# A change to a kernel

A Trainium2 kernel in Tile for eight cores. Each change is traced through the code before it is run; then its result is given, and at the end why.

## The inputs

From the reference program:

~~~python
kernel_name = 'mk_flamingo_gated_d1_seqx_r4_3a1bd9'
~~~

The reference program's inputs, by name, type and shape, before any split over the cores:

~~~text
x: bfloat16 [16, 256, 256]
ctx_1024: bfloat16 [16, 77, 256]
g_xattn: bfloat16 [1]
g_ffn: bfloat16 [1]
L0_xattn_gamma_media: bfloat16 [256]
L0_xattn_beta_media: bfloat16 [256]
L0_xattn_gamma_lat: bfloat16 [256]
L0_xattn_beta_lat: bfloat16 [256]
L0_xattn_Wq: bfloat16 [256, 1024]
L0_xattn_bq: bfloat16 [1024]
L0_xattn_Wkv: bfloat16 [256, 2048]
L0_xattn_bkv: bfloat16 [2048]
L0_xattn_Wo: bfloat16 [1024, 256]
L0_xattn_bo: bfloat16 [256]
L0_ffn_router_weight: bfloat16 [8, 256]
L0_ffn_correction_bias: bfloat16 [8]
L0_ffn_w_gate: bfloat16 [8, 256, 128]
L0_ffn_w_up: bfloat16 [8, 256, 128]
L0_ffn_w_down: bfloat16 [8, 128, 256]
L0_ffn_sw_gate: bfloat16 [256, 128]
L0_ffn_sw_up: bfloat16 [256, 128]
L0_ffn_sw_down: bfloat16 [128, 256]
~~~

## The kernel

This version passes the check below.

~~~python
import concourse.bass as bass
from concourse import mybir
from concourse.masks import make_identity
from concourse.libnrt import PhysicalAddress, get_dma_mask_from_physical, logical_to_physical_core_id
BF = mybir.dt.bfloat16
F32 = mybir.dt.float32
U32 = mybir.dt.uint32
ALU = mybir.AluOpType
ACTF = mybir.ActivationFunctionType
AX = mybir.AxisListType
ENG = mybir.EngineType
EPS = 1e-5
SCALE = 128.0 ** -0.5
NL = 77
NK = 333
KW = (128, 128, 77)
def input_shard_spec():
    return {
        "x": (("core_a", "core_b", "hbm"), None, None),
        "ctx_1024": (("core_a", "core_b", "hbm"), None, None),
    }
def kernel(tc, ins, outs):
    nc = tc.nc
    out = outs[0]
    p = "L0_xattn_"
    f = "L0_ffn_"
    with tc.sbuf_pool(name="const", bufs=1) as cp, tc.sbuf_pool(name="work", bufs=2) as wp, \
            tc.psum_pool(name="pA", bufs=2) as pA, tc.psum_pool(name="pP", bufs=3) as pP, \
            tc.psum_pool(name="pO", bufs=1) as pO, \
            tc.manual_schedule(engines={ENG.PE, ENG.Activation, ENG.DVE, ENG.SP}):
        xt = [cp.tile([128, 2, 256], BF, name=f"xt{b}") for b in range(2)]
        ct = cp.tile([NL, 2, 256], BF, name="ct")
        xv = ins["x"].rearrange("b (t p) d -> b p t d", p=128)
        RA = cp.tile([8, 128], BF, name="RA")
        RB = cp.tile([24, 128], BF, name="RB")
        wq = [cp.tile([128, 2, 512], BF, name=f"wq{i}") for i in range(2)]
        wk = [cp.tile([128, 2, 512], BF, name=f"wk{i}") for i in range(2)]
        wv = cp.tile([128, 2, 1024], BF, name="wv")
        wo = cp.tile([128, 8, 256], BF, name="wo")
        bo = cp.tile([128, 256], BF, name="bo")
        g2 = cp.tile([128, 2], BF, name="g2")
        rw = cp.tile([8, 256], BF, name="rw")
        cb = cp.tile([128, 8], BF, name="cb")
        wg = cp.tile([128, 8, 2, 128], BF, name="wg")
        wu = cp.tile([128, 8, 2, 128], BF, name="wu")
        wd = cp.tile([128, 8, 256], BF, name="wd")
        wgs = cp.tile([128, 1, 2, 128], BF, name="wgs")
        wus = cp.tile([128, 1, 2, 128], BF, name="wus")
        wds = cp.tile([128, 1, 256], BF, name="wds")
        wqv = ins[p + "Wq"].rearrange("(c p) n -> p c n", p=128)
        wkvv = ins[p + "Wkv"].rearrange("(c p) n -> p c n", p=128)
        def rows(n):
            return ins[p + n].rearrange("(r c) -> r c", c=128)
        S = nc.sync.dma_start
        A = nc.scalar.dma_start
        S(out=xt[0][:], in_=xv[0])
        A(out=ct[:], in_=ins["ctx_1024"].rearrange("b p d -> p b d"))
        S(out=RA[4:6, :], in_=rows("gamma_lat"))
        A(out=RA[6:8, :], in_=rows("beta_lat"))
        S(out=RA[0:2, :], in_=rows("gamma_media"))
        A(out=RA[2:4, :], in_=rows("beta_media"))
        S(out=xt[1][:], in_=xv[1])
        S(out=wk[0][:], in_=wkvv[:, :, 0:512])
        A(out=RB[0:8, :], in_=rows("bq"))
        S(out=wq[0][:], in_=wqv[:, :, 0:512])
        A(out=RB[8:24, :], in_=rows("bkv"))
        S(out=wv[:], in_=wkvv[:, :, 1024:2048])
        S(out=wk[1][:], in_=wkvv[:, :, 512:1024])
        S(out=wq[1][:], in_=wqv[:, :, 512:1024])
        late = {
            0: [(wo[:], ins[p + "Wo"].rearrange("(h p) d -> p h d", p=128))],
            1: [(g2[:, 0:1], ins["g_xattn"][:].partition_broadcast(128)),
                (g2[:, 1:2], ins["g_ffn"][:].partition_broadcast(128)),
                (bo[:], ins[p + "bo"][:].partition_broadcast(128)),
                (rw[:], ins[f + "router_weight"][:]),
                (cb[:], ins[f + "correction_bias"][:].partition_broadcast(128))],
            3: [(wg[:], ins[f + "w_gate"].rearrange("e (p c) i -> p e c i", c=2))],
            5: [(wu[:], ins[f + "w_up"].rearrange("e (p c) i -> p e c i", c=2))],
            7: [(wd[:], ins[f + "w_down"].rearrange("e i d -> i e d"))],
            8: [(wgs[:, 0], ins[f + "sw_gate"].rearrange("(p c) i -> p c i", c=2)),
                (wus[:, 0], ins[f + "sw_up"].rearrange("(p c) i -> p c i", c=2)),
                (wds[:, 0], ins[f + "sw_down"][:])],
        }
        ident = cp.tile([128, 128], BF, name="ident")
        mh = cp.tile([128, 4], F32, name="mh")
        nc.gpsimd.memset(mh[:], -0.5)
        make_identity(nc, ident[:])
        io8 = cp.tile([128, 8], F32, name="io8")
        nc.gpsimd.iota(io8[:], pattern=[[1, 8]], base=0, channel_multiplier=0,
                       allow_small_or_imprecise_dtypes=True)
        zz = cp.tile([128, 512], BF, name="zz")
        nc.vector.memset(zz[:], 0.0)
        pw = pA.tile([128, 2, 512], F32, name="pw", tag="A")
        for i in range(10):
            nc.tensor.matmul(pw[:, i % 2], lhsT=zz[:, 0:128], rhs=zz[:], start=True, stop=True)
        warm = cp.tile([128, 4], F32, name="warm")
        nc.scalar.activation(warm[:], zz[:, 0:4], ACTF.Sqrt)
        kvT = [[cp.tile([128, NK], BF, name=f"kvT{b}_{c}") for c in range(2)] for b in range(2)]
        cvA = cp.tile([128, 8], F32, name="cvA")
        cvB = cp.tile([128, 24], F32, name="cvB")
        bqs = cp.tile([128, 8], F32, name="bqs")
        bvb = cp.tile([128, 8], BF, name="bvb")
        def stats(srcs, ns):
            k = len(srcs)
            st = wp.tile([128, k, 6], F32, name="st", tag=f"st{k}")
            mv = wp.tile([128, k, 2], F32, name="mv", tag=f"mv{k}")
            for i, (s_, n) in enumerate(zip(srcs, ns)):
                nc.vector.bn_stats(st[:n, i], s_)
                nc.vector.bn_aggr(mv[:n, i], st[:n, i])
            return mv
        lnst = {}
        def ln_stats(b, fast=False):
            mv = stats([xt[b][:, 0], xt[b][:, 1]], [128, 128])
            mvc = stats([ct[:, b]], [NL])
            rs = wp.tile([128, 3], F32, name="rs", tag="rs")
            nc.vector.tensor_scalar(rs[:, 0:2], mv[:, :, 1], 1.0 + EPS, EPS * EPS, op0=ALU.mult, op1=ALU.add)
            nc.vector.tensor_scalar(rs[:, 2:3], mh[:, 2:3], 0.0, 1.0, op0=ALU.mult, op1=ALU.add)
            nc.vector.tensor_scalar(rs[:NL, 2:3], mvc[:NL, 0, 1:2], EPS, None, op0=ALU.add)
            if fast:
                nc.scalar.activation(rs[:], rs[:], ACTF.Sqrt)
                nc.scalar.activation(warm[:], mh[:], ACTF.Exp)
                nc.vector.reciprocal(rs[:], rs[:])
            else:
                nc.gpsimd.tensor_tensor(rs[:], rs[:], mh[:, 0:3], op=ALU.pow)
            lnst[b] = (mv, mvc, rs)
        def ln_norm(b):
            mv, mvc, rs = lnst[b]
            xls = []
            for i in range(2):
                xl = wp.tile([128, 256], BF, name="xl", tag="xl")
                nc.vector.tensor_scalar(xl[:], xt[b][:, i], mv[:, i, 0:1], rs[:, i:i + 1],
                                        op0=ALU.subtract, op1=ALU.mult)
                xls.append(xl)
            cl = wp.tile([NL, 256], BF, name="cl", tag="cl")
            nc.vector.tensor_scalar(cl[:], ct[:, b], mvc[:NL, 0, 0:1], rs[:NL, 2:3],
                                    op0=ALU.subtract, op1=ALU.mult)
            lnst["x", b] = (xls, cl)
        def ln_tr(b):
            xls, cl = lnst["x", b]
            pts = [pP.tile([128, NK], BF, name=f"ptx{c}", tag="P") for c in range(2)]
            for i in range(2):
                for c in range(2):
                    nc.tensor.transpose(pts[c][:, i * 128:(i + 1) * 128], xls[i][:, c * 128:(c + 1) * 128], ident[:])
            for c in range(2):
                nc.tensor.transpose(pts[c][:, 256:NK], cl[:, c * 128:(c + 1) * 128], ident[0:NL, 0:NL])
            for o, n_, lo in ((0, 256, 4), (256, NL, 0)):
                nc.scalar.activation(kvT[b][0][:, o:o + n_], pts[0][:, o:o + n_], ACTF.Identity,
                                     bias=cvA[:, lo + 2:lo + 3], scale=cvA[:, lo:lo + 1])
                nc.vector.tensor_scalar(kvT[b][1][:, o:o + n_], pts[1][:, o:o + n_], cvA[:, lo + 1:lo + 2],
                                        cvA[:, lo + 3:lo + 4], op0=ALU.mult, op1=ALU.add)
        ln_stats(0, True)
        pr = pP.tile([128, 8], BF, name="pr", tag="P")
        nc.tensor.transpose(pr[:], RA[:], ident[0:8, 0:8])
        nc.vector.tensor_copy(cvA[:], pr[:])
        ln_norm(0)
        ln_tr(0)
        pr = pP.tile([128, 24], BF, name="prb", tag="P")
        nc.tensor.transpose(pr[:], RB[:], ident[0:24, 0:24])
        nc.vector.tensor_copy(cvB[:], pr[:])
        nc.vector.tensor_scalar(bqs[:], cvB[:, 0:8], SCALE, None, op0=ALU.mult)
        qT = [cp.tile([128, 256], BF, name=f"qT{i}") for i in range(16)]
        kT = [cp.tile([128, NK], BF, name=f"kT{i}") for i in range(16)]
        v = [[cp.tile([128, 1024], BF, name=f"v{b}_{k}") for k in range(3)] for b in range(2)]
        def proj_k(i):
            b, h = divmod(i, 8)
            w, o = wk[h // 4], (h % 4) * 128
            ps = pP.tile([128, NK], F32, name="psk", tag="P")
            for c in range(2):
                nc.tensor.matmul(ps[:], lhsT=w[:, c, o:o + 128], rhs=kvT[b][c][:], start=(c == 0), stop=(c == 1))
            nc.vector.tensor_copy(kT[i][:], ps[:])
        def proj_q(i):
            b, h = divmod(i, 8)
            w, o = wq[h // 4], (h % 4) * 128
            ps = pP.tile([128, 256], F32, name="psq", tag="P")
            for c in range(2):
                nc.tensor.matmul(ps[:], lhsT=w[:, c, o:o + 128], rhs=kvT[b][c][:, 0:256],
                                 start=(c == 0), stop=(c == 1))
            nc.scalar.activation(qT[i][:], ps[:], ACTF.Identity, bias=bqs[:, h:h + 1], scale=SCALE)
        def proj_v(b, k, n, dve):
            n_ = KW[k]
            ps = pP.tile([128, 512], F32, name="psv", tag="P")
            for c in range(2):
                nc.tensor.matmul(ps[:n_], lhsT=kvT[b][c][:, k * 128:k * 128 + n_],
                                 rhs=wv[:, c, n * 512:(n + 1) * 512], start=(c == 0), stop=(c == 1))
            (nc.vector.tensor_copy if dve else nc.scalar.copy)(v[b][k][:n_, n * 512:(n + 1) * 512], ps[:n_])
        oT = [cp.tile([128, 256], BF, name=f"oT{i}") for i in range(16)]
        P4 = [cp.tile([128, 2, 384], BF, name=f"P{i}") for i in range(4)]
        aT4 = [cp.tile([128, 6, 128], BF, name=f"aT{i}") for i in range(4)]
        for t_ in P4:
            nc.gpsimd.memset(t_[:, :, NK:384], 0.0)
        sims, nms = {}, {}
        def sim(i):
            ps = pA.tile([128, 2, 512], F32, name="pss", tag="A")
            for qt in range(2):
                nc.tensor.matmul(ps[:, qt, 0:NK], lhsT=qT[i][:, qt * 128:(qt + 1) * 128], rhs=kT[i][:],
                                 start=True, stop=True)
            nm = wp.tile([128, 2], F32, name="nm", tag="nm", bufs=4)
            nc.vector.tensor_reduce(nm[:], ps[:, :, 0:NK], axis=AX.X, op=ALU.max, negate=True)
            sims[i], nms[i] = ps, nm
        sums = {}
        def expo(i):
            ps, nm, P = sims[i], nms[i], P4[i % 4]
            sm = wp.tile([128, 2], F32, name="sm", tag="sm", bufs=4)
            for qt in range(2):
                nc.scalar.activation(P[:, qt, 0:NK], ps[:, qt, 0:NK], ACTF.Exp, bias=nm[:, qt:qt + 1],
                                     accum_out=sm[:, qt:qt + 1])
            sums[i] = sm
        def trans(i):
            P, sm = P4[i % 4], sums[i]
            rc = wp.tile([128, 2], F32, name="rc", tag="rc", bufs=4)
            nc.vector.reciprocal(rc[:], sm[:])
            for qt in range(2):
                nc.vector.tensor_scalar(P[:, qt, 0:NK], P[:, qt, 0:NK], rc[:, qt:qt + 1], None, op0=ALU.mult)
            if i == 15:
                return
            nc.sync.dma_start_transpose(out=aT4[i % 4][:], in_=P[:].rearrange("p a k -> p (a k)"))
        def trans_pe(i):
            P = P4[i % 4]
            pt = pP.tile([128, 6, 128], BF, name="ptp", tag="P")
            for qt in range(2):
                for k in range(3):
                    nc.tensor.transpose(pt[:, qt * 3 + k], P[:, qt, k * 128:(k + 1) * 128], ident[:])
            nc.vector.tensor_copy(aT4[i % 4][:], pt[:])
        def av(i):
            b, h = divmod(i, 8)
            aT = aT4[i % 4][:].rearrange("p (a k) q -> p k a q", a=2)
            po = pO.tile([128, 256], F32, name="po", tag="O")
            for k in range(3):
                n_ = KW[k]
                nc.tensor.matmul(po[:].rearrange("p (a q) -> p a q", a=2), lhsT=v[b][k][:n_, h * 128:(h + 1) * 128],
                                 rhs=aT[:n_, k], start=(k == 0), stop=(k == 2))
            nc.scalar.copy(oT[i][:], po[:])
        tg = cp.tile([128, 2], F32, name="tg")
        rwT = cp.tile([128, 2, 8], BF, name="rwT")
        cbf = cp.tile([128, 8], F32, name="cbf")
        bot = cp.tile([128, 256], F32, name="bot")
        xb = [cp.tile([128, 2, 256], F32, name=f"xb{b}") for b in range(2)]
        x2 = [cp.tile([128, 2, 256], F32, name=f"x2{b}") for b in range(2)]
        ob = [cp.tile([128, 512], BF, name=f"ob{b}") for b in range(2)]
        every = [cp.tile([128, 8, n_], BF, name=f"every{g}") for g, n_ in enumerate((512, 256, 256))]
        M = {}
        def prep():
            nc.scalar.activation(tg[:], g2[:], ACTF.Tanh)
            nc.gpsimd.tensor_copy(cbf[:], cb[:])
            nc.gpsimd.tensor_copy(bvb[:], cvB[:, 16:24])
            pr2 = pP.tile([128, 2, 8], BF, name="pr2", tag="P")
            rwv = rw[:].rearrange("e (p c) -> e c p", c=2)
            for c in range(2):
                nc.tensor.transpose(pr2[:, c, :], rwv[:, c, :], ident[0:8, 0:8])
            nc.vector.tensor_copy(rwT[:], pr2[:])
        def fold_bias():
            pbv = pP.tile([128, 256], F32, name="pbv", tag="P")
            for h in range(8):
                nc.tensor.matmul(pbv[:], lhsT=bvb[:, h:h + 1].to_broadcast([128, 128]), rhs=wo[:, h, :],
                                 start=(h == 0), stop=(h == 7))
            nc.vector.tensor_tensor(bot[:], pbv[:], bo[:], op=ALU.add)
            nc.gpsimd.tensor_scalar(bot[:], bot[:], tg[:, 0:1], None, op0=ALU.mult)
            for b in range(2):
                for t in range(2):
                    nc.gpsimd.tensor_tensor(xb[b][:, t], xt[b][:, t], bot[:], op=ALU.add)
        def mid_wo(b, t, hs=range(8)):
            if 0 in hs:
                M["wo", b, t] = pP.tile([128, 256], F32, name="pwo", tag="P")
            po = M["wo", b, t]
            for h in hs:
                nc.tensor.matmul(po[:], lhsT=oT[b * 8 + h][:, t * 128:(t + 1) * 128], rhs=wo[:, h, :],
                                 start=(h == 0), stop=(h == 7))
            if 7 in hs:
                nc.vector.scalar_tensor_tensor(x2[b][:, t], po[:], tg[:, 0:1], xb[b][:, t],
                                               op0=ALU.mult, op1=ALU.add)
        def mid_stats(b):
            mv = stats([x2[b][:, 0], x2[b][:, 1]], [128, 128])
            rs = wp.tile([128, 3], F32, name="rs2", tag="rs")
            nc.vector.tensor_scalar(rs[:, 0:2], mv[:, :, 1], EPS, None, op0=ALU.add)
            nc.gpsimd.tensor_tensor(rs[:, 0:2], rs[:, 0:2], mh[:, 0:2], op=ALU.pow)
            M["s", b] = (mv, rs)
        def mid_norm(b):
            mv, rs = M["s", b]
            xls = []
            for i in range(2):
                xl = wp.tile([128, 256], BF, name="xl2", tag="xl")
                nc.vector.tensor_scalar(xl[:], x2[b][:, i], mv[:, i, 0:1], rs[:, i:i + 1],
                                        op0=ALU.subtract, op1=ALU.mult)
                xls.append(xl)
            M["xl", b] = xls
        def mid_tr(b):
            pt = pP.tile([128, 2, 256], BF, name="pt2", tag="P")
            for i in range(2):
                xlv = M["xl", b][i][:].rearrange("t (p c) -> t c p", c=2)
                for c in range(2):
                    nc.tensor.transpose(pt[:, c, i * 128:(i + 1) * 128], xlv[:, c, :], ident[:])
            xnT = wp.tile([128, 2, 256], BF, name="xnT", tag="xnT")
            nc.vector.tensor_copy(xnT[:], pt[:])
            M["xnT", b] = xnT
        def mid_logits(b):
            xnT = M["xnT", b]
            pl = pP.tile([128, 2, 8], F32, name="pl", tag="P")
            for t in range(2):
                for c in range(2):
                    nc.tensor.matmul(pl[:, t, :], lhsT=xnT[:, c, t * 128:(t + 1) * 128], rhs=rwT[:, c, :],
                                     start=(c == 0), stop=(c == 1))
            sg = wp.tile([128, 2, 8], F32, name="sg", tag="sg")
            nc.scalar.activation(sg[:], pl[:], ACTF.Tanh, scale=0.5)
            g = nc.vector
            g.tensor_scalar(sg[:], sg[:], 0.5, 0.5, op0=ALU.mult, op1=ALU.add)
            sc = wp.tile([128, 2, 8], F32, name="sc", tag="sc")
            g.tensor_tensor(sc[:], sg[:], cbf[:].unsqueeze(1).to_broadcast([128, 2, 8]), op=ALU.add)
            s4 = sc[:].rearrange("p t (g a c) -> p (t g) a c", g=2, a=2)
            mx = wp.tile([128, 4, 2], F32, name="mx", tag="mx")
            mn = wp.tile([128, 4, 2], F32, name="mn", tag="mn")
            g.tensor_tensor(mx[:], s4[:, :, :, 0], s4[:, :, :, 1], op=ALU.max)
            g.tensor_tensor(mn[:], s4[:, :, :, 0], s4[:, :, :, 1], op=ALU.min)
            t1 = wp.tile([128, 4], F32, name="t1", tag="t1")
            t2 = wp.tile([128, 4], F32, name="t2", tag="t2")
            t3 = wp.tile([128, 4], F32, name="t3", tag="t3")
            g.tensor_tensor(t1[:], mx[:, :, 0], mx[:, :, 1], op=ALU.max)
            g.tensor_tensor(t2[:], mx[:, :, 0], mx[:, :, 1], op=ALU.min)
            g.tensor_tensor(t3[:], mn[:, :, 0], mn[:, :, 1], op=ALU.max)
            g.tensor_tensor(t2[:], t2[:], t3[:], op=ALU.max)
            g.tensor_tensor(t1[:], t1[:], t2[:], op=ALU.add)
            gs = t1[:].rearrange("p (t g) -> p t g", g=2)
            gm = wp.tile([128, 2, 2], F32, name="gm", tag="gm")
            g.tensor_tensor(gm[:, :, 0], gs[:, :, 0], gs[:, :, 1], op=ALU.is_ge)
            g.tensor_tensor(gm[:, :, 1], gs[:, :, 0], gs[:, :, 1], op=ALU.is_lt)
            mk = wp.tile([128, 2, 8], F32, name="mk", tag="mk")
            g.tensor_tensor(mk[:].rearrange("p t (g e) -> p t g e", g=2),
                            sc[:].rearrange("p t (g e) -> p t g e", g=2),
                            gm[:].unsqueeze(3).to_broadcast([128, 2, 2, 4]), op=ALU.mult)
            M["mk", b] = (mk, sg)
        def mid_topk(b):
            mk, sg = M["mk", b]
            m8 = wp.tile([128, 2, 8], F32, name="m8", tag="m8")
            i8 = wp.tile([128, 2, 8], U32, name="i8", tag="i8")
            for t in range(2):
                nc.vector.max(m8[:, t], mk[:, t])
            for t in range(2):
                nc.vector.max_index(i8[:, t], m8[:, t], mk[:, t])
            oh = wp.tile([128, 2, 8], F32, name="oh", tag="oh")
            oh2 = wp.tile([128, 2, 8], F32, name="oh2", tag="oh2")
            iob = io8[:].unsqueeze(1).to_broadcast([128, 2, 8])
            nc.vector.tensor_tensor(oh[:], iob, i8[:, :, 0:1].to_broadcast([128, 2, 8]), op=ALU.is_equal)
            nc.vector.tensor_tensor(oh2[:], iob, i8[:, :, 1:2].to_broadcast([128, 2, 8]), op=ALU.is_equal)
            nc.vector.tensor_tensor(oh[:], oh[:], oh2[:], op=ALU.add)
            nc.vector.tensor_tensor(oh[:], oh[:], sg[:], op=ALU.mult)
            ws = wp.tile([128, 2], F32, name="ws", tag="ws")
            nc.vector.tensor_reduce(ws[:], oh[:], axis=AX.X, op=ALU.add)
            nc.vector.tensor_scalar(ws[:], ws[:], 1e-20, None, op0=ALU.add)
            nc.vector.reciprocal(ws[:], ws[:])
            cm = wp.tile([128, 2, 8], BF, name="cm", tag="cm")
            nc.vector.tensor_tensor(cm[:], oh[:], ws[:].unsqueeze(2).to_broadcast([128, 2, 8]), op=ALU.mult)
            M["cm", b] = cm
        def mid_comb(b):
            cm = M["cm", b]
            cB = wp.tile([128, 8, 256], BF, name="cB", tag="cB")
            for e0 in range(0, 8, 2):
                pc = pP.tile([128, 2, 256], F32, name="pc", tag="P")
                for j in range(2):
                    for t in range(2):
                        nc.tensor.matmul(pc[:, j, t * 128:(t + 1) * 128],
                                         lhsT=cm[:, t, e0 + j:e0 + j + 1].to_broadcast([128, 128]),
                                         rhs=ident[:], start=True, stop=True)
                nc.scalar.copy(cB[:, e0:e0 + 2], pc[:])
            M["cB", b] = cB
        def up(b, e0):
            xnT = M["xnT", b]
            sh = e0 == 8
            ne = 1 if sh else 2
            pg = pA.tile([128, 2, 2, 256], F32, name="pg", tag="A")
            for k, w in enumerate((wgs, wus) if sh else (wg, wu)):
                for j in range(ne):
                    for c in range(2):
                        nc.tensor.matmul(pg[:, k, j], lhsT=w[:, j if sh else e0 + j, c, :], rhs=xnT[:, c, :],
                                         start=(c == 0), stop=(c == 1))
            s = wp.tile([128, 2, 256], BF, name="s", tag="s")
            nc.scalar.activation(s[:, 0:ne], pg[:, 0, 0:ne], ACTF.Silu)
            su = wp.tile([128, 2, 256], BF, name="su", tag="su", bufs=6)
            nc.vector.tensor_tensor(su[:, 0:ne], s[:, 0:ne], pg[:, 1, 0:ne], op=ALU.mult)
            M["su", b, e0] = su
        def comb(b, e0):
            if e0 == 8:
                M["hs", b, 8] = M["su", b, 8]
                return
            hs = wp.tile([128, 2, 256], BF, name="hs", tag="hs", bufs=5)
            nc.vector.tensor_tensor(hs[:], M["su", b, e0][:], M["cB", b][:, e0:e0 + 2], op=ALU.mult)
            M["hs", b, e0] = hs
        def down(b, e0, ts=(0, 1)):
            if ("py", b) not in M:
                M["py", b] = [(pO, pP)[t].tile([128, 256], F32, name=f"py{t}", tag="OP"[t]) for t in range(2)]
            hs = M["hs", b, e0]
            ne = 1 if e0 == 8 else 2
            for t in ts:
                for j in range(ne):
                    nc.tensor.matmul(M["py", b][t][:], lhsT=hs[:, j, t * 128:(t + 1) * 128],
                                     rhs=wds[:, 0, :] if e0 == 8 else wd[:, e0 + j, :],
                                     start=(e0 == 8), stop=(e0 == 6 and j == 1))
        def final(b, t):
            nc.vector.scalar_tensor_tensor(ob[b][:, t * 256:(t + 1) * 256], M["py", b][t][:], tg[:, 1:2],
                                           x2[b][:, t], op0=ALU.mult, op1=ALU.add)
        ov = out.rearrange("(r b) (t p) d -> b p r t d", r=8, p=128)
        pieces = [(0, 0, 2), (1, 0, 1), (1, 1, 1)]
        def gather(g, cc):
            b, t0, nt = pieces[g]
            ev = every[g]
            recv = cc.sems[g]
            mine = ob[b][:, t0 * 256:(t0 + nt) * 256]
            for arm in tc.SwitchCoreId([ENG.Pool, ENG.SP], n=256):
                rank = arm.logical % 8
                first = arm.logical - rank
                def phys(r):
                    return logical_to_physical_core_id((first + r) % 128, arm.node_id_4, trn_type="TRN2")
                if rank:
                    dst = PhysicalAddress.from_phys(phys(0))
                    cc.remote_dma(ev[:, rank], mine, remote_sem=recv, pid=dst.pnc, routing_id=dst.rid,
                                  dma_engine_mask=get_dma_mask_from_physical(phys(rank), phys(0)))
                else:
                    if g == 0:
                        cc.wait_entry_barrier(synchronizes=[ev[:]])
                    n = sum(get_dma_mask_from_physical(phys(r), phys(0)).bit_count() for r in range(1, 8))
                    nc.sync.dma_start(out=ov[b, :, 0, t0:t0 + nt], in_=mine.rearrange("p (t d) -> p t d", t=nt))
                    cc.wait_inc(recv, n, acquire=[ev[:]])
                    for t in range(nt):
                        nc.sync.dma_start(out=ov[b, :, 1:8, t0 + t], in_=ev[:, 1:8, t * 256:(t + 1) * 256])
        proj_k(0)
        proj_q(0)
        proj_k(1)
        proj_q(1)
        sim(0)
        proj_k(2)
        proj_q(2)
        sim(1)
        extra = {
            0: [lambda: ln_stats(1)],
            1: [lambda: ln_norm(1)],
            2: [lambda: ln_tr(1)],
            4: [prep],
            6: [fold_bias],
            10: [lambda: mid_wo(0, 0)],
            11: [lambda: mid_wo(0, 1), lambda: mid_stats(0)],
            12: [lambda: mid_norm(0)],
            13: [lambda: mid_tr(0)],
            14: [lambda: mid_logits(0)],
            15: [lambda: mid_topk(0)],
        }
        for i in range(16):
            expo(i)
            if i + 3 < 16:
                proj_k(i + 3)
                proj_q(i + 3)
            if i < 12:
                m, k = divmod(i, 3)
                proj_v(m // 2, k, m % 2, i % 2 == 1)
            if i >= 2:
                av(i - 2)
            trans(i)
            if i + 2 < 16:
                sim(i + 2)
            for o_, i_ in late.get(i, ()):
                S(out=o_, in_=i_)
            for fn in extra.get(i, ()):
                fn()
        with tc.collective(replica_groups=[list(range(8))], shared_outs=[e[:] for e in every], sems=3) as cc:
            nc.scalar.activation(warm[:], mh[:], ACTF.Silu)
            up(0, 8)
            mid_wo(1, 0, range(6))
            mid_wo(1, 1, range(6))
            trans_pe(15)
            av(14)
            up(0, 0)
            mid_wo(1, 0, [6])
            mid_wo(1, 1, [6])
            av(15)
            mid_comb(0)
            mid_wo(1, 0, [7])
            mid_wo(1, 1, [7])
            mid_stats(1)
            up(0, 2)
            comb(0, 8)
            comb(0, 0)
            down(0, 8)
            down(0, 0)
            mid_norm(1)
            comb(0, 2)
            up(0, 4)
            mid_tr(1)
            down(0, 2)
            mid_logits(1)
            comb(0, 4)
            up(0, 6)
            down(0, 4)
            mid_topk(1)
            comb(0, 6)
            up(1, 8)
            down(0, 6)
            up(1, 0)
            mid_comb(1)
            final(0, 0)
            final(0, 1)
            gather(0, cc)
            comb(1, 8)
            comb(1, 0)
            up(1, 2)
            down(1, 8)
            comb(1, 2)
            up(1, 4)
            down(1, 0)
            comb(1, 4)
            up(1, 6)
            down(1, 2)
            down(1, 4)
            comb(1, 6)
            down(1, 6, (0,))
            final(1, 0)
            gather(1, cc)
            down(1, 6, (1,))
            final(1, 1)
            gather(2, cc)
~~~

## The check

Each version is built for the chip and then run in the instruction-level simulator with its race detector on. The run must end, and the outputs must be finite and agree with the reference within bounds. A version can fail by a data race, a semaphore race, a deadlock, NaN or inf, wrong values, a read of memory that it has not written, or a refusal by the build. The simulator fills memory that was never written with NaN and refuses most reads of bytes that still belong to an earlier tile. Tile gives a tile its slot at its first write; tiles of one tag take their slots in the order in which the code first writes them, while other ready work may be reordered; a deadlock over slots is found when the kernel is built. The race detector takes semaphore waits and drains, with what follows from them, as order. Queue order serves between TensorE's matmuls and transposes, except in the row-tile case below; on another engine it does not order a compute instruction's write after an earlier compute instruction's read, whatever the distance. It also counts as data races, when nothing orders them, two engines on one PSUM bank and 32-partition quadrant, reads included; two matmuls from different row tiles of one tiling mode into one bank and quadrant; and two Pool instructions in which different Q7 cores both read or both write the same 16 partitions, the cores being counted from each operand's start partition. A wait on an engine's compute instruction covers its earlier compute instructions. Most reads of SBUF or PSUM bytes last written under another tensor's name are refused, padding included.

## Change 1, to the kernel above

~~~diff
--- before.py
+++ after.py
@@ -123,16 +123,16 @@
             else:
                 nc.gpsimd.tensor_tensor(rs[:], rs[:], mh[:, 0:3], op=ALU.pow)
             lnst[b] = (mv, mvc, rs)
-        def ln_norm(b):
+        def ln_norm(b, eng):
             mv, mvc, rs = lnst[b]
             xls = []
             for i in range(2):
                 xl = wp.tile([128, 256], BF, name="xl", tag="xl")
-                nc.vector.tensor_scalar(xl[:], xt[b][:, i], mv[:, i, 0:1], rs[:, i:i + 1],
-                                        op0=ALU.subtract, op1=ALU.mult)
+                eng.tensor_scalar(xl[:], xt[b][:, i], mv[:, i, 0:1], rs[:, i:i + 1],
+                                  op0=ALU.subtract, op1=ALU.mult)
                 xls.append(xl)
             cl = wp.tile([NL, 256], BF, name="cl", tag="cl")
-            nc.vector.tensor_scalar(cl[:], ct[:, b], mvc[:NL, 0, 0:1], rs[:NL, 2:3],
+            eng.tensor_scalar(cl[:], ct[:, b], mvc[:NL, 0, 0:1], rs[:NL, 2:3],
                                     op0=ALU.subtract, op1=ALU.mult)
             lnst["x", b] = (xls, cl)
         def ln_tr(b):
@@ -152,7 +152,7 @@
         pr = pP.tile([128, 8], BF, name="pr", tag="P")
         nc.tensor.transpose(pr[:], RA[:], ident[0:8, 0:8])
         nc.vector.tensor_copy(cvA[:], pr[:])
-        ln_norm(0)
+        ln_norm(0, nc.vector)
         ln_tr(0)
         pr = pP.tile([128, 24], BF, name="prb", tag="P")
         nc.tensor.transpose(pr[:], RB[:], ident[0:24, 0:24])
@@ -183,12 +183,19 @@
                 nc.tensor.matmul(ps[:n_], lhsT=kvT[b][c][:, k * 128:k * 128 + n_],
                                  rhs=wv[:, c, n * 512:(n + 1) * 512], start=(c == 0), stop=(c == 1))
             (nc.vector.tensor_copy if dve else nc.scalar.copy)(v[b][k][:n_, n * 512:(n + 1) * 512], ps[:n_])
-        oT = [cp.tile([128, 256], BF, name=f"oT{i}") for i in range(16)]
+        dq = []
+        def dstep(n=1):
+            for _ in range(min(n, len(dq))):
+                dq.pop(0)()
+        GR = ((0, 4), (4, 4), (8, 4), (12, 2), (14, 2))
+        gof = {g0 + j: (g, j) for g, (g0, n_) in enumerate(GR) for j in range(n_)}
+        oG = [cp.tile([128, 2, n_ * 128], BF, name=f"oG{g}") for g, (_, n_) in enumerate(GR)]
+        oT = [cp.tile([128, 2 * n_, 128], BF, name=f"oT{g}") for g, (_, n_) in enumerate(GR)]
         P4 = [cp.tile([128, 2, 384], BF, name=f"P{i}") for i in range(4)]
         aT4 = [cp.tile([128, 6, 128], BF, name=f"aT{i}") for i in range(4)]
         for t_ in P4:
             nc.gpsimd.memset(t_[:, :, NK:384], 0.0)
-        sims, nms = {}, {}
+        sims, nms, sums = {}, {}, {}
         def sim(i):
             ps = pA.tile([128, 2, 512], F32, name="pss", tag="A")
             for qt in range(2):
@@ -196,24 +203,17 @@
                                  start=True, stop=True)
             nm = wp.tile([128, 2], F32, name="nm", tag="nm", bufs=4)
             nc.vector.tensor_reduce(nm[:], ps[:, :, 0:NK], axis=AX.X, op=ALU.max, negate=True)
+            dstep()
             sims[i], nms[i] = ps, nm
-        sums = {}
         def expo(i):
             ps, nm, P = sims[i], nms[i], P4[i % 4]
-            sm = wp.tile([128, 2], F32, name="sm", tag="sm", bufs=4)
+            sm = wp.tile([128, 2], F32, name="sm", tag="sm", bufs=6)
             for qt in range(2):
                 nc.scalar.activation(P[:, qt, 0:NK], ps[:, qt, 0:NK], ACTF.Exp, bias=nm[:, qt:qt + 1],
                                      accum_out=sm[:, qt:qt + 1])
             sums[i] = sm
-        def trans(i):
-            P, sm = P4[i % 4], sums[i]
-            rc = wp.tile([128, 2], F32, name="rc", tag="rc", bufs=4)
-            nc.vector.reciprocal(rc[:], sm[:])
-            for qt in range(2):
-                nc.vector.tensor_scalar(P[:, qt, 0:NK], P[:, qt, 0:NK], rc[:, qt:qt + 1], None, op0=ALU.mult)
-            if i == 15:
-                return
-            nc.sync.dma_start_transpose(out=aT4[i % 4][:], in_=P[:].rearrange("p a k -> p (a k)"))
+            if i < 15:
+                nc.sync.dma_start_transpose(out=aT4[i % 4][:], in_=P[:].rearrange("p a k -> p (a k)"))
         def trans_pe(i):
             P = P4[i % 4]
             pt = pP.tile([128, 6, 128], BF, name="ptp", tag="P")
@@ -223,16 +223,29 @@
             nc.vector.tensor_copy(aT4[i % 4][:], pt[:])
         def av(i):
             b, h = divmod(i, 8)
-            aT = aT4[i % 4][:].rearrange("p (a k) q -> p k a q", a=2)
-            po = pO.tile([128, 256], F32, name="po", tag="O")
-            for k in range(3):
-                n_ = KW[k]
-                nc.tensor.matmul(po[:].rearrange("p (a q) -> p a q", a=2), lhsT=v[b][k][:n_, h * 128:(h + 1) * 128],
-                                 rhs=aT[:n_, k], start=(k == 0), stop=(k == 2))
-            nc.scalar.copy(oT[i][:], po[:])
+            g, j = gof[i]
+            aT = aT4[i % 4]
+            rc = wp.tile([128, 2], F32, name="rc", tag="rc", bufs=4)
+            nc.vector.reciprocal(rc[:], sums[i][:])
+            po = pO.tile([128, 2, 128], F32, name="po", tag="O")
+            for qt in range(2):
+                for k in range(3):
+                    n_ = KW[k]
+                    nc.tensor.matmul(po[:, qt], lhsT=aT[:n_, qt * 3 + k, :], rhs=v[b][k][:n_, h * 128:(h + 1) * 128],
+                                     start=(k == 0), stop=(k == 2))
+            nc.vector.tensor_tensor(oG[g][:, :, j * 128:(j + 1) * 128], po[:],
+                                    rc[:].unsqueeze(2).to_broadcast([128, 2, 128]), op=ALU.mult)
+            dstep()
+            if j == GR[g][1] - 1 and g < 4:
+                nc.sync.dma_start_transpose(out=oT[g][:], in_=oG[g][:].rearrange("p a k -> p (a k)"))
+        def o_tr():
+            pt = pP.tile([128, 4, 128], BF, name="pto", tag="P")
+            for a_ in range(4):
+                nc.tensor.transpose(pt[:, a_], oG[4][:, a_ // 2, (a_ % 2) * 128:(a_ % 2 + 1) * 128], ident[:])
+            nc.vector.tensor_copy(oT[4][:], pt[:])
         tg = cp.tile([128, 2], F32, name="tg")
         rwT = cp.tile([128, 2, 8], BF, name="rwT")
-        cbf = cp.tile([128, 8], F32, name="cbf")
+        cb5 = cp.tile([128, 8], F32, name="cb5")
         bot = cp.tile([128, 256], F32, name="bot")
         xb = [cp.tile([128, 2, 256], F32, name=f"xb{b}") for b in range(2)]
         x2 = [cp.tile([128, 2, 256], F32, name=f"x2{b}") for b in range(2)]
@@ -241,7 +254,7 @@
         M = {}
         def prep():
             nc.scalar.activation(tg[:], g2[:], ACTF.Tanh)
-            nc.gpsimd.tensor_copy(cbf[:], cb[:])
+            nc.gpsimd.tensor_scalar(cb5[:], cb[:], 0.5, None, op0=ALU.add)
             nc.gpsimd.tensor_copy(bvb[:], cvB[:, 16:24])
             pr2 = pP.tile([128, 2, 8], BF, name="pr2", tag="P")
             rwv = rw[:].rearrange("e (p c) -> e c p", c=2)
@@ -263,24 +276,33 @@
                 M["wo", b, t] = pP.tile([128, 256], F32, name="pwo", tag="P")
             po = M["wo", b, t]
             for h in hs:
-                nc.tensor.matmul(po[:], lhsT=oT[b * 8 + h][:, t * 128:(t + 1) * 128], rhs=wo[:, h, :],
+                nc.tensor.matmul(po[:], lhsT=oT[gof[b * 8 + h][0]][:, t * GR[gof[b * 8 + h][0]][1] + gof[b * 8 + h][1], :],
+                                 rhs=wo[:, h, :],
                                  start=(h == 0), stop=(h == 7))
             if 7 in hs:
                 nc.vector.scalar_tensor_tensor(x2[b][:, t], po[:], tg[:, 0:1], xb[b][:, t],
                                                op0=ALU.mult, op1=ALU.add)
         def mid_stats(b):
-            mv = stats([x2[b][:, 0], x2[b][:, 1]], [128, 128])
-            rs = wp.tile([128, 3], F32, name="rs2", tag="rs")
-            nc.vector.tensor_scalar(rs[:, 0:2], mv[:, :, 1], EPS, None, op0=ALU.add)
-            nc.gpsimd.tensor_tensor(rs[:, 0:2], rs[:, 0:2], mh[:, 0:2], op=ALU.pow)
+            st = wp.tile([128, 2, 6], F32, name="st2", tag="st2")
+            mv = wp.tile([128, 2, 2], F32, name="mv2", tag="mv2")
+            rs = wp.tile([128, 2], F32, name="rs2", tag="rs2")
             M["s", b] = (mv, rs)
-        def mid_norm(b):
+            def one(t):
+                nc.vector.bn_stats(st[:, t], x2[b][:, t])
+            def agg():
+                for t in range(2):
+                    nc.vector.bn_aggr(mv[:, t], st[:, t])
+            def fin():
+                nc.vector.tensor_scalar(rs[:], mv[:, :, 1], EPS, None, op0=ALU.add)
+                nc.gpsimd.tensor_tensor(rs[:], rs[:], mh[:, 0:2], op=ALU.pow)
+            dq.extend([lambda: one(0), lambda: one(1), agg, fin])
+        def mid_norm(b, eng):
             mv, rs = M["s", b]
             xls = []
             for i in range(2):
                 xl = wp.tile([128, 256], BF, name="xl2", tag="xl")
-                nc.vector.tensor_scalar(xl[:], x2[b][:, i], mv[:, i, 0:1], rs[:, i:i + 1],
-                                        op0=ALU.subtract, op1=ALU.mult)
+                eng.tensor_scalar(xl[:], x2[b][:, i], mv[:, i, 0:1], rs[:, i:i + 1],
+                                  op0=ALU.subtract, op1=ALU.mult)
                 xls.append(xl)
             M["xl", b] = xls
         def mid_tr(b):
@@ -299,68 +321,78 @@
                 for c in range(2):
                     nc.tensor.matmul(pl[:, t, :], lhsT=xnT[:, c, t * 128:(t + 1) * 128], rhs=rwT[:, c, :],
                                      start=(c == 0), stop=(c == 1))
-            sg = wp.tile([128, 2, 8], F32, name="sg", tag="sg")
-            nc.scalar.activation(sg[:], pl[:], ACTF.Tanh, scale=0.5)
-            g = nc.vector
-            g.tensor_scalar(sg[:], sg[:], 0.5, 0.5, op0=ALU.mult, op1=ALU.add)
-            sc = wp.tile([128, 2, 8], F32, name="sc", tag="sc")
-            g.tensor_tensor(sc[:], sg[:], cbf[:].unsqueeze(1).to_broadcast([128, 2, 8]), op=ALU.add)
-            s4 = sc[:].rearrange("p t (g a c) -> p (t g) a c", g=2, a=2)
-            mx = wp.tile([128, 4, 2], F32, name="mx", tag="mx")
-            mn = wp.tile([128, 4, 2], F32, name="mn", tag="mn")
-            g.tensor_tensor(mx[:], s4[:, :, :, 0], s4[:, :, :, 1], op=ALU.max)
-            g.tensor_tensor(mn[:], s4[:, :, :, 0], s4[:, :, :, 1], op=ALU.min)
-            t1 = wp.tile([128, 4], F32, name="t1", tag="t1")
-            t2 = wp.tile([128, 4], F32, name="t2", tag="t2")
-            t3 = wp.tile([128, 4], F32, name="t3", tag="t3")
-            g.tensor_tensor(t1[:], mx[:, :, 0], mx[:, :, 1], op=ALU.max)
-            g.tensor_tensor(t2[:], mx[:, :, 0], mx[:, :, 1], op=ALU.min)
-            g.tensor_tensor(t3[:], mn[:, :, 0], mn[:, :, 1], op=ALU.max)
-            g.tensor_tensor(t2[:], t2[:], t3[:], op=ALU.max)
-            g.tensor_tensor(t1[:], t1[:], t2[:], op=ALU.add)
-            gs = t1[:].rearrange("p (t g) -> p t g", g=2)
-            gm = wp.tile([128, 2, 2], F32, name="gm", tag="gm")
-            g.tensor_tensor(gm[:, :, 0], gs[:, :, 0], gs[:, :, 1], op=ALU.is_ge)
-            g.tensor_tensor(gm[:, :, 1], gs[:, :, 0], gs[:, :, 1], op=ALU.is_lt)
-            mk = wp.tile([128, 2, 8], F32, name="mk", tag="mk")
-            g.tensor_tensor(mk[:].rearrange("p t (g e) -> p t g e", g=2),
-                            sc[:].rearrange("p t (g e) -> p t g e", g=2),
-                            gm[:].unsqueeze(3).to_broadcast([128, 2, 2, 4]), op=ALU.mult)
-            M["mk", b] = (mk, sg)
-        def mid_topk(b):
-            mk, sg = M["mk", b]
-            m8 = wp.tile([128, 2, 8], F32, name="m8", tag="m8")
-            i8 = wp.tile([128, 2, 8], U32, name="i8", tag="i8")
-            for t in range(2):
-                nc.vector.max(m8[:, t], mk[:, t])
-            for t in range(2):
-                nc.vector.max_index(i8[:, t], m8[:, t], mk[:, t])
-            oh = wp.tile([128, 2, 8], F32, name="oh", tag="oh")
-            oh2 = wp.tile([128, 2, 8], F32, name="oh2", tag="oh2")
-            iob = io8[:].unsqueeze(1).to_broadcast([128, 2, 8])
-            nc.vector.tensor_tensor(oh[:], iob, i8[:, :, 0:1].to_broadcast([128, 2, 8]), op=ALU.is_equal)
-            nc.vector.tensor_tensor(oh2[:], iob, i8[:, :, 1:2].to_broadcast([128, 2, 8]), op=ALU.is_equal)
-            nc.vector.tensor_tensor(oh[:], oh[:], oh2[:], op=ALU.add)
-            nc.vector.tensor_tensor(oh[:], oh[:], sg[:], op=ALU.mult)
-            ws = wp.tile([128, 2], F32, name="ws", tag="ws")
-            nc.vector.tensor_reduce(ws[:], oh[:], axis=AX.X, op=ALU.add)
-            nc.vector.tensor_scalar(ws[:], ws[:], 1e-20, None, op0=ALU.add)
-            nc.vector.reciprocal(ws[:], ws[:])
-            cm = wp.tile([128, 2, 8], BF, name="cm", tag="cm")
-            nc.vector.tensor_tensor(cm[:], oh[:], ws[:].unsqueeze(2).to_broadcast([128, 2, 8]), op=ALU.mult)
-            M["cm", b] = cm
-        def mid_comb(b):
-            cm = M["cm", b]
-            cB = wp.tile([128, 8, 256], BF, name="cB", tag="cB")
-            for e0 in range(0, 8, 2):
-                pc = pP.tile([128, 2, 256], F32, name="pc", tag="P")
-                for j in range(2):
-                    for t in range(2):
-                        nc.tensor.matmul(pc[:, j, t * 128:(t + 1) * 128],
-                                         lhsT=cm[:, t, e0 + j:e0 + j + 1].to_broadcast([128, 128]),
-                                         rhs=ident[:], start=True, stop=True)
-                nc.scalar.copy(cB[:, e0:e0 + 2], pc[:])
-            M["cB", b] = cB
+            T = {}
+            def tl(n, shape, dt=F32):
+                T[n] = wp.tile(shape, dt, name=n, tag=n)
+                return T[n]
+            V = nc.vector
+            th = tl("th", [128, 2, 8])
+            nc.scalar.activation(th[:], pl[:], ACTF.Tanh, scale=0.5)
+            def s1():
+                V.scalar_tensor_tensor(tl("sc", [128, 2, 8])[:], th[:], 0.5,
+                                       cb5[:].unsqueeze(1).to_broadcast([128, 2, 8]), op0=ALU.mult, op1=ALU.add)
+                V.tensor_scalar(tl("sg", [128, 2, 8])[:], th[:], 0.5, 0.5, op0=ALU.mult, op1=ALU.add)
+            def s2():
+                s4 = T["sc"][:].rearrange("p t (g a c) -> p (t g) a c", g=2, a=2)
+                V.tensor_tensor(tl("mx", [128, 4, 2])[:], s4[:, :, :, 0], s4[:, :, :, 1], op=ALU.max)
+                V.tensor_tensor(tl("mn", [128, 4, 2])[:], s4[:, :, :, 0], s4[:, :, :, 1], op=ALU.min)
+            def s3():
+                mx, mn = T["mx"], T["mn"]
+                V.tensor_tensor(tl("t2", [128, 4])[:], mx[:, :, 0], mx[:, :, 1], op=ALU.min)
+                V.tensor_tensor(tl("t3", [128, 4])[:], mn[:, :, 0], mn[:, :, 1], op=ALU.max)
+                V.tensor_tensor(tl("t1", [128, 4])[:], mx[:, :, 0], mx[:, :, 1], op=ALU.max)
+            def s4_():
+                V.tensor_tensor(T["t2"][:], T["t2"][:], T["t3"][:], op=ALU.max)
+            def s5():
+                V.tensor_tensor(T["t1"][:], T["t1"][:], T["t2"][:], op=ALU.add)
+            def s6():
+                gs = T["t1"][:].rearrange("p (t g) -> p t g", g=2)
+                gm = tl("gm", [128, 2, 2])
+                V.tensor_tensor(gm[:, :, 0], gs[:, :, 0], gs[:, :, 1], op=ALU.is_ge)
+                V.tensor_tensor(gm[:, :, 1], gs[:, :, 0], gs[:, :, 1], op=ALU.is_lt)
+            def s7():
+                V.tensor_tensor(tl("mk", [128, 2, 8])[:].rearrange("p t (g e) -> p t g e", g=2),
+                                T["sc"][:].rearrange("p t (g e) -> p t g e", g=2),
+                                T["gm"][:].unsqueeze(3).to_broadcast([128, 2, 2, 4]), op=ALU.mult)
+            def s8():
+                m8 = tl("m8", [128, 2, 8])
+                for t in range(2):
+                    V.max(m8[:, t], T["mk"][:, t])
+            def s9():
+                i8 = tl("i8", [128, 2, 8], U32)
+                for t in range(2):
+                    V.max_index(i8[:, t], T["m8"][:, t], T["mk"][:, t])
+            def s10():
+                iob = io8[:].unsqueeze(1).to_broadcast([128, 2, 8])
+                V.tensor_tensor(tl("oh", [128, 2, 8])[:], iob, T["i8"][:, :, 0:1].to_broadcast([128, 2, 8]),
+                                op=ALU.is_equal)
+                V.tensor_tensor(tl("oh2", [128, 2, 8])[:], iob, T["i8"][:, :, 1:2].to_broadcast([128, 2, 8]),
+                                op=ALU.is_equal)
+            def s11():
+                V.tensor_tensor(T["oh"][:], T["oh"][:], T["oh2"][:], op=ALU.add)
+            def s12():
+                V.tensor_tensor(T["oh"][:], T["oh"][:], T["sg"][:], op=ALU.mult)
+            def s13():
+                V.tensor_reduce(tl("ws", [128, 2])[:], T["oh"][:], axis=AX.X, op=ALU.add)
+            def s14():
+                V.tensor_scalar(T["ws"][:], T["ws"][:], 1e-20, None, op0=ALU.add)
+            def s15():
+                V.reciprocal(T["ws"][:], T["ws"][:])
+            def s16():
+                V.tensor_tensor(tl("cm", [128, 2, 8], BF)[:], T["oh"][:],
+                                T["ws"][:].unsqueeze(2).to_broadcast([128, 2, 8]), op=ALU.mult)
+                M["cm", b] = T["cm"]
+            M["cB", b] = wp.tile([128, 8, 256], BF, name="cB", tag="cB")
+            dq.extend([s1, s2, s3, s4_, s5, s6, s7, s8, s9, s10, s11, s12, s13, s14, s15, s16])
+        def cbc(b, e0):
+            cm, cB = M["cm", b], M["cB", b]
+            pc = pP.tile([128, 2, 256], F32, name="pc", tag="P")
+            for j in range(2):
+                for t in range(2):
+                    nc.tensor.matmul(pc[:, j, t * 128:(t + 1) * 128],
+                                     lhsT=cm[:, t, e0 + j:e0 + j + 1].to_broadcast([128, 128]),
+                                     rhs=ident[:], start=True, stop=True)
+            nc.scalar.copy(cB[:, e0:e0 + 2], pc[:])
         def up(b, e0):
             xnT = M["xnT", b]
             sh = e0 == 8
@@ -373,8 +405,9 @@
                                          start=(c == 0), stop=(c == 1))
             s = wp.tile([128, 2, 256], BF, name="s", tag="s")
             nc.scalar.activation(s[:, 0:ne], pg[:, 0, 0:ne], ACTF.Silu)
-            su = wp.tile([128, 2, 256], BF, name="su", tag="su", bufs=6)
+            su = wp.tile([128, 2, 256], BF, name="su", tag="su", bufs=8)
             nc.vector.tensor_tensor(su[:, 0:ne], s[:, 0:ne], pg[:, 1, 0:ne], op=ALU.mult)
+            dstep()
             M["su", b, e0] = su
         def comb(b, e0):
             if e0 == 8:
@@ -382,6 +415,7 @@
                 return
             hs = wp.tile([128, 2, 256], BF, name="hs", tag="hs", bufs=5)
             nc.vector.tensor_tensor(hs[:], M["su", b, e0][:], M["cB", b][:, e0:e0 + 2], op=ALU.mult)
+            dstep()
             M["hs", b, e0] = hs
         def down(b, e0, ts=(0, 1)):
             if ("py", b) not in M:
@@ -424,34 +458,35 @@
         proj_q(0)
         proj_k(1)
         proj_q(1)
+        ln_stats(1)
         sim(0)
+        ln_norm(1, nc.gpsimd)
+        proj_v(0, 0, 0, False)
         proj_k(2)
         proj_q(2)
         sim(1)
+        vq = [(m // 2, k, m % 2) for m in range(4) for k in range(3)][1:]
         extra = {
-            0: [lambda: ln_stats(1)],
-            1: [lambda: ln_norm(1)],
+            0: [lambda: proj_v(*vq.pop(0), False)],
             2: [lambda: ln_tr(1)],
             4: [prep],
             6: [fold_bias],
-            10: [lambda: mid_wo(0, 0)],
-            11: [lambda: mid_wo(0, 1), lambda: mid_stats(0)],
-            12: [lambda: mid_norm(0)],
-            13: [lambda: mid_tr(0)],
-            14: [lambda: mid_logits(0)],
-            15: [lambda: mid_topk(0)],
+            11: [lambda: mid_wo(0, 0)],
+            12: [lambda: mid_wo(0, 1), lambda: mid_stats(0)],
+            13: [lambda: dstep(99), lambda: mid_norm(0, nc.gpsimd)],
+            14: [lambda: mid_tr(0)],
+            15: [lambda: mid_logits(0)],
         }
         for i in range(16):
             expo(i)
             if i + 3 < 16:
                 proj_k(i + 3)
                 proj_q(i + 3)
-            if i < 12:
-                m, k = divmod(i, 3)
-                proj_v(m // 2, k, m % 2, i % 2 == 1)
+                dstep()
             if i >= 2:
                 av(i - 2)
-            trans(i)
+            if vq:
+                proj_v(*vq.pop(0), i % 3 == 2)
             if i + 2 < 16:
                 sim(i + 2)
             for o_, i_ in late.get(i, ()):
@@ -460,51 +495,64 @@
                 fn()
         with tc.collective(replica_groups=[list(range(8))], shared_outs=[e[:] for e in every], sems=3) as cc:
             nc.scalar.activation(warm[:], mh[:], ACTF.Silu)
+            trans_pe(15)
             up(0, 8)
-            mid_wo(1, 0, range(6))
-            mid_wo(1, 1, range(6))
-            trans_pe(15)
             av(14)
+            mid_wo(1, 0, range(4))
+            mid_wo(1, 1, range(4))
+            av(15)
             up(0, 0)
-            mid_wo(1, 0, [6])
-            mid_wo(1, 1, [6])
-            av(15)
-            mid_comb(0)
-            mid_wo(1, 0, [7])
-            mid_wo(1, 1, [7])
+            mid_wo(1, 0, (4, 5))
+            mid_wo(1, 1, (4, 5))
+            o_tr()
+            up(0, 2)
+            mid_wo(1, 0, (6, 7))
+            mid_wo(1, 1, (6, 7))
+            dstep(99)
             mid_stats(1)
-            up(0, 2)
+            dstep(99)
+            up(0, 4)
+            cbc(0, 0)
+            cbc(0, 2)
+            mid_norm(1, nc.vector)
             comb(0, 8)
             comb(0, 0)
             down(0, 8)
             down(0, 0)
-            mid_norm(1)
+            cbc(0, 4)
+            cbc(0, 6)
             comb(0, 2)
-            up(0, 4)
+            up(0, 6)
             mid_tr(1)
             down(0, 2)
             mid_logits(1)
             comb(0, 4)
-            up(0, 6)
+            dstep(1)
+            up(1, 8)
             down(0, 4)
-            mid_topk(1)
+            dstep(2)
             comb(0, 6)
-            up(1, 8)
+            dstep(2)
+            up(1, 0)
+            dstep(2)
             down(0, 6)
-            up(1, 0)
-            mid_comb(1)
             final(0, 0)
+            dstep(2)
             final(0, 1)
+            dstep(2)
             gather(0, cc)
+            up(1, 2)
+            dstep(99)
+            for e in (0, 2, 4, 6):
+                cbc(1, e)
             comb(1, 8)
             comb(1, 0)
-            up(1, 2)
             down(1, 8)
+            up(1, 4)
             comb(1, 2)
-            up(1, 4)
             down(1, 0)
+            up(1, 6)
             comb(1, 4)
-            up(1, 6)
             down(1, 2)
             down(1, 4)
             comb(1, 6)
~~~

### Trace

1. The diff, hunk by hunk.
- `ln_norm(b, eng)`: the engine becomes a parameter; tags `xl`, `cl`.
- `ln_norm(0, nc.vector)`: as before.
- New `dq`/`dstep`, `GR`, `gof`, `oG[g]`; `oT` becomes five tiles `[128, 2n, 128]`.
- `sim`, `expo`: `dstep()` added, `sm` gets 6 buffers, the DMA transpose of P moves into `expo`; `trans` goes.
- `av`: operands swapped, normalisation after the matmul, a DMA transpose per group; `o_tr` is new.
- `cb5` replaces `cbf`.
- `mid_wo` indexes by group; `mid_stats` uses tags `st2`, `mv2`, `rs2` through `dq`; `mid_norm` takes an engine.
- `mid_logits` and top-k become sixteen closures; `cbc` replaces `mid_comb`.
- `up`, `comb`: `su` gets 8 buffers, `dstep()` added.
- Main loop and tail reordered; `vq` feeds `proj_v`.

2. `ln_norm(1, nc.gpsimd)`. Are the operands legal on Pool? `xt`, `ct`, `mv`, `mvc` and `rs` are all SBUF, and the two scalars are both F32. Every operand starts at partition 0, so each Q7 core keeps its own 16 partitions in both the `pow` and the `tensor_scalar`. The `xl` slots were last read by the transposes of `ln_tr(0)`, earlier in program order. `rs` is fully written: columns 0:2 and 2:3 over 128 rows, then `:NL`, then the `pow`. `ln_stats(1)` stands before `ln_norm(1, ...)`, so writer precedes reader. Closed.

3. Attention numerics. `expo` writes `P = exp(s - max)` and `sm`, then issues `dma_start_transpose(out=aT4[i % 4]...)` for i < 15. The pad NK:384 is still zeroed by the Pool memset. Block a of the flat 768 columns is `qt*3+k`, and `av` reads `aT[:n_, qt * 3 + k, :]` as lhsT (keys by queries) against v (keys by 128). `po[:, qt]` is thus queries by d, with the query on the partition. `sums[i]` is also per query, so `oG = po * rc` is the row normalisation. The row sum is at least about 1 because the maximum is subtracted. Head 15 goes through `trans_pe(15)`, also unnormalised, then `av(15)`. Consistent.

4. PSUM flags in `av`. The qt=0 group runs k=0..2, then qt=1 opens with `start=True` in the same bank. The Trainium skill (PSUM) says such a start clears bits, not data, and group qt=0 is already complete. No accumulation is lost. `pO` has one slot, released by the DVE `tensor_tensor`; the next `av` waits on that earlier instruction.

5. Group layout. `oG[g]` flat column is `qt*n*128 + j*128 + d`, so transposed block a = `qt*n + j`. `mid_wo` reads `t * GR[g][1] + j`. For head 13: g=3, j=1, n=2, t=1 gives block 3 of 4. For head 5: g=1, j=1, t=1 gives block 5 of 8. `o_tr` has a_ = 2*qt + j with n=2, the same order. Its `pto` is 128 × 1 KiB bf16, one bank, each 128-element run even and aligned. Indices are right.

6. Are all `oT` tiles written before being read? Groups 0 and 1 finish at av(3) in trip 5 and av(7) in trip 9; `mid_wo(0,0)` is in trip 11. Group 2 finishes at av(11), trip 13; `mid_wo(1,·,range(4))` is in the tail. Group 3 finishes at av(13), trip 15; it is read by (4,5). Group 4: av(14), av(15), then `o_tr`, then (6,7). Both j values of `oG[4]` are written by then. Closed.

7. Do two transpose streams meet? All DMA transposes issue from `nc.sync`, so there is one stream, and different groups use different buffers. The last is group 3, before the collective opens; group 4 is excluded by `g < 4`. Tile keeps transposes and remote sends apart. An `oG` transpose waits on DVE work whose inputs came from SP transposes issued earlier, so SP cannot wait on itself.

8. `vq`. The first item (0,0,0) runs before the loop. Trip 0 pops (0,1,0), then in `extra` (0,2,0). Trip 1 pops (0,0,1), trip 2 (0,1,1), trip 3 (0,2,1), trip 4 (1,0,0), and trip 9 (1,2,1), the last. av(0) in trip 2 needs three n=0 pieces: all issued. av(4) in trip 6 needs n=1: issued by trip 3. av(8) in trip 10 needs batch 1: n=0 done in trip 6. `ln_tr(1)` in trip 2 precedes (1,0,0) and proj_k(8) in trip 5.

9. `dq` in the loop. `mid_stats(0)` in trip 12 queues one(0), one(1), agg, fin, after `mid_wo(0,1)` wrote x2. In trip 13, av(11) pops one(0), sim(15) pops one(1), and `dstep(99)` runs agg and fin before `mid_norm(0, nc.gpsimd)`. Does any reader run before its queued writer? Not here. `st2`/`mv2` share tags with `stats` at k=2, with identical shapes.

10. `dq` for top-k of batch 0. `mid_logits(0)` queues s1–s16 in trip 15. up(0,8) takes s1, av(14) s2, av(15) s3, up(0,0) s4_, up(0,2) s5, and `dstep(99)` s6–s16. `M["cm", 0]` exists before `cbc(0,0)`. Then `mid_stats(1)` and another `dstep(99)` precede `mid_norm(1, nc.vector)`, and both x2[1] halves are written by the (6,7) calls.

11. Batch 1. After `mid_logits(1)`: comb(0,4) s1, dstep s2, up(1,8) s3, two more s4_ and s5, comb(0,6) s6, two s7 and s8, up(1,0) s9, two s10 and s11, after final(0,0) s12 and s13, after final(0,1) s14 and s15, up(1,2) s16. `cbc(1, e)` comes after. Closed by `dstep(99)` after `up(1, 2)`.

12. Closure values. `0.5*th + (cb+0.5)` equals sigmoid + cb; `sg` is separate. s3 writes t2, t3, t1 before s4_ and s5 use them. `ws` and `oh` are written before being updated. Each tag is used by two batches with two buffers. Deferred `tl` calls also cause no slot trouble: each tag's order is batch 0, then batch 1.

13. Slots in `pP` (3 banks). In the tail two `pwo` tiles stay open from `range(4)` to (6,7). Meanwhile only `pto` uses `pP`; `up` uses `pA`, `av` uses `pO`. 2+1 = 3 fits, and the earlier `ptp` and `pl` readers come earlier in program order. Later `py1` holds one slot and `pc`, `pt2`, `pl` rotate in two. py for batch 1 first writes after final(0,0) and final(0,1). `cB` has two slots and two tiles.

14. `su` with 8 buffers: the ninth is (1,4), reusing (0,8), read by `down(0, 8)` much earlier. `hs` with 5: the fifth tile is (1,0), and (1,2) reuses (0,0), read by `down(0,0)`. Every comb stands before its down; start is on e0=8, issued first, and stop on e0=6 last.

15. SBUF growth is about 8 KiB for `oG` plus small tiles; the large const tiles sum to roughly 125 KiB, far from 208 KiB. Removed names `trans`, `mid_topk`, `mid_comb` and `cbf` have no remaining uses.

16. Every dependency runs backward in program order, and the deferred steps run before their readers. No fault was found. The riskiest new access is `mid_wo` reading `oT` after a grouped transpose; it closes with `if j == GR[g][1] - 1 and g < 4` together with `o_tr()` before the (6, 7) calls. The forecast is a pass; the residual risk lies in builder rules for the wider transposes.

Verdict before the run: it passes the check (chance of passing: 85 in 100).

### Result

The version passed the check.

## Why change 1 passed

A near version read memory that it had not written, or went out of bounds:

~~~text
concourse.bass_interp.WorkerFailure: Worker process crashed during simulation: 1 (exit code 1), 2 (exit code 1), 3 (exit code 1), 4 (exit code 1), 5 (exit code 1), 6 (exit code 1), 7 (exit code 1), 8 (exit code 1)
Worker 1 raised RuntimeError: Attempt to read data for sbuf tensor rs2_797 (id: 166) accessed memory that's uninitialized
(The other workers' errors are in this exception's `raised`, and on stderr.)
~~~

From that version to this one:

~~~diff
--- before.py
+++ after.py
@@ -474,5 +474,5 @@
             11: [lambda: mid_wo(0, 0)],
             12: [lambda: mid_wo(0, 1), lambda: mid_stats(0)],
-            13: [lambda: dstep(1), lambda: mid_norm(0, nc.gpsimd)],
+            13: [lambda: dstep(99), lambda: mid_norm(0, nc.gpsimd)],
             14: [lambda: mid_tr(0)],
             15: [lambda: mid_logits(0)],
~~~

The place that the near version breaks is the deferred statistics of batch 0. `mid_stats(0)` in trip 12 only queues `one(0)`, `one(1)`, `agg` and `fin`; an instruction exists only when `dstep` pops its closure. `mid_norm(0, nc.gpsimd)` in trip 13 is emitted directly and reads `rs[:, i:i + 1]`, which `fin` writes.

In trip 13 two pops come before `extra`: `av(11)` takes `one(0)` and `sim(15)` takes `one(1)`. The `dstep()` after `proj_q` is skipped, since 13 + 3 is not below 16. `agg` and `fin` remain. The printed line `13: [lambda: dstep(99), lambda: mid_norm(0, nc.gpsimd)]` emits both before the reader.

The near version has `dstep(1)` there. It pops only `agg`, so the Pool `tensor_scalar` stands in the program before any write to `rs`. The message names `rs2_797` as uninitialized, and the tile's name is `rs2`. The message does not print the reader, but only this entry's `dstep` count differs, and both versions run batch 1's `fin` before `mid_norm(1, nc.vector)`, which leaves `mid_norm(0, ...)` as the read that comes too early.

The deciding rule comes from the code and the message: Tile's ordering follows emitted accesses, so a writer still in `dq` gives the read nothing to wait on. Batch 1 is kept by the `dstep(99)` between `mid_stats(1)` and `mid_norm(1, nc.vector)`.

On a chip. No chip run of this version is shown, and a pass in the simulator leaves that open.

The trace in hindsight. Step 9 decided it: it counted the pops of trip 13 and closed the doubt with the `dstep(99)` that runs `agg` and `fin`, the very line in which the near version differs.

Step 11 is false in its last words, "Closed by `dstep(99)` after `up(1, 2)`". By its own count, fifteen closures are gone before `up(1, 2)`, whose `dstep()` pops s16; that `dstep(99)` finds `dq` empty.

Step 16 names the grouped `oT` read as the riskiest access; the near run shows that changing one number, in the `dstep` before the `rs2` read, makes the kernel fail. The result also settles that step's doubt about builder rules for the wider transposes, as far as build and simulator go.

To carry over. When a change moves instructions into a queue of closures popped by other calls, count the pops up to each directly emitted reader and check that the writer's closure is among them.
